# A change to a kernel

A Trainium2 kernel in raw Bass. Each change is traced through the code before it is run; then its result is given, and at the end why.

## The inputs

From the reference program:

~~~python
kernel_name = 'mk_xattn_seq_d4_seqx_r8_a71ed6'
~~~

The reference program's inputs, by name, type and shape:

~~~text
x: float32 [8, 256, 128]
ctx_1024: float32 [8, 256, 128]
mask_1x1xSxS2_ik0: int32 [1, 1, 256, 256]
mask_1x1xSxS2_if1: int32 [1, 1, 256, 256]
L0_xattn_wq_s: float32 [128, 128]
L0_xattn_bq_s: float32 [128]
L0_xattn_wk_s: float32 [128, 128]
L0_xattn_bk_s: float32 [128]
L0_xattn_wv_s: float32 [128, 128]
L0_xattn_bv_s: float32 [128]
L0_xattn_wo_s: float32 [128, 128]
L0_xattn_bo_s: float32 [128]
L0_xattn_wq_c: float32 [128, 128]
L0_xattn_bq_c: float32 [128]
L0_xattn_wk_c: float32 [128, 128]
L0_xattn_bk_c: float32 [128]
L0_xattn_wv_c: float32 [128, 128]
L0_xattn_bv_c: float32 [128]
L0_xattn_wo_c: float32 [128, 128]
L0_xattn_bo_c: float32 [128]
L0_xattn_ff1_w: float32 [128, 512]
L0_xattn_ff1_b: float32 [512]
L0_xattn_ff2_w: float32 [512, 128]
L0_xattn_ff2_b: float32 [128]
L0_xattn_ln1_g: float32 [128]
L0_xattn_ln1_b: float32 [128]
L0_xattn_ln2_g: float32 [128]
L0_xattn_ln2_b: float32 [128]
L0_xattn_ln3_g: float32 [128]
L0_xattn_ln3_b: float32 [128]
L1_xattn_Wq1: float32 [16, 128, 8]
L1_xattn_Wk1: float32 [16, 128, 8]
L1_xattn_Wv1: float32 [16, 128, 8]
L1_xattn_Wq2: float32 [16, 128, 8]
L1_xattn_Wk2: float32 [16, 128, 8]
L1_xattn_Wv2: float32 [16, 128, 8]
L1_xattn_ln1_g: float32 [128]
L1_xattn_ln1_b: float32 [128]
L1_xattn_ln2_g: float32 [128]
L1_xattn_ln2_b: float32 [128]
L1_xattn_ln3_g: float32 [128]
L1_xattn_ln3_b: float32 [128]
L1_xattn_fc1_w: float32 [128, 128]
L1_xattn_fc1_b: float32 [128]
L1_xattn_fc2_w: float32 [128, 128]
L1_xattn_fc2_b: float32 [128]
L2_xattn_e_wq: float32 [128, 128]
L2_xattn_e_wk: float32 [128, 128]
L2_xattn_e_wv: float32 [128, 128]
L2_xattn_e_wm: float32 [128, 128]
L2_xattn_e_w1: float32 [128, 256]
L2_xattn_e_w2: float32 [256, 128]
L2_xattn_e_g1: float32 [128]
L2_xattn_e_b1: float32 [128]
L2_xattn_e_g2: float32 [128]
L2_xattn_e_b2: float32 [128]
L2_xattn_d_wq0: float32 [128, 128]
L2_xattn_d_wk0: float32 [128, 128]
L2_xattn_d_wv0: float32 [128, 128]
L2_xattn_d_wm0: float32 [128, 128]
L2_xattn_d_wq1: float32 [128, 128]
L2_xattn_d_wk1: float32 [128, 128]
L2_xattn_d_wv1: float32 [128, 128]
L2_xattn_d_wm1: float32 [128, 128]
L2_xattn_d_w1: float32 [128, 256]
L2_xattn_d_w2: float32 [256, 128]
L2_xattn_d_g0: float32 [128]
L2_xattn_d_b0: float32 [128]
L2_xattn_d_g1: float32 [128]
L2_xattn_d_b1: float32 [128]
L2_xattn_d_g2: float32 [128]
L2_xattn_d_b2: float32 [128]
L3_xattn_sa_ln_g: float32 [128]
L3_xattn_sa_ln_b: float32 [128]
L3_xattn_sa_in_w: float32 [384, 128]
L3_xattn_sa_in_b: float32 [384]
L3_xattn_sa_out_w: float32 [128, 128]
L3_xattn_sa_out_b: float32 [128]
L3_xattn_ca_q_ln_g: float32 [128]
L3_xattn_ca_q_ln_b: float32 [128]
L3_xattn_ca_kv_ln_g: float32 [128]
L3_xattn_ca_kv_ln_b: float32 [128]
L3_xattn_ca_in_w: float32 [384, 128]
L3_xattn_ca_in_b: float32 [384]
L3_xattn_ca_out_w: float32 [128, 128]
L3_xattn_ca_out_b: float32 [128]
L3_xattn_moe_ln_g: float32 [128]
L3_xattn_moe_ln_b: float32 [128]
L3_xattn_router_w: float32 [8, 128]
L3_xattn_router_b: float32 [8]
L3_xattn_e_fc1_w: float32 [8, 512, 128]
L3_xattn_e_fc1_b: float32 [8, 512]
L3_xattn_e_fc2_w: float32 [8, 128, 512]
L3_xattn_e_fc2_b: float32 [8, 128]
~~~

## The kernel

This version passes the check below. Parts that the changes do not touch are left out, as marked.

~~~python
import concourse.bass as bass
from concourse import mybir
from contextlib import ExitStack
import numpy as np
BATCHES, SEQ, D = 8, 256, 128
HEADS, HD = 16, 8
LHEADS, LHD = 8, 16
EXPERTS, DFF = 8, 512
# ... lines 9 to 15 stand in the diff
LAST_STREAMS = BATCHES // NB - ROUNDS * STREAMS
GROUP = 4
GROUPS = HEADS // GROUP
PV_ROWS = 32
PAIRS = GROUP * NB
P_TILES = 3
TILES = PAIRS // 2
# ... lines 23 to 28 stand in the diff
MATS = [
    [("L0_q", 128), ("L0_k", 128), ("L0_v", 128), ("L0_o", 128), ("L0_cq", 128), ("L0_ck", 128), ("L0_cv", 128),
     ("L0_co", 128), ("L0_f1", 512), ("L0_f2", 512)],
    [("L1_q", 128), ("L1_k", 128), ("L1_v", 128), ("L1_cq", 128), ("L1_ck", 128), ("L1_cv", 128), ("L1_f1", 128),
     ("L1_f2", 128)],
    [("E_q", 128), ("E_k", 128), ("E_v", 128), ("E_m", 128), ("E_f1", 256), ("E_f2", 256),
     ("S_q", 128), ("S_k", 128), ("S_v", 128), ("S_m", 128), ("C_q", 128), ("C_k", 128), ("C_v", 128), ("C_m", 128),
# ... lines 36 to 43 stand in the diff
        ("L3_bq", 1), ("L3_bk", 1), ("L3_bv", 1), ("L3_cbq", 1), ("L3_cbk", 1), ("L3_cbv", 1),
        ("L3_g1", 1), ("L3_b1", 1), ("L3_g2", 1), ("L3_b2", 1), ("L3_gk", 1), ("L3_bkv", 1), ("L3_g3", 1), ("L3_b3", 1),
        ("M_fb1", EXPERTS * DFF // 128)]
# ... lines 47 to 52 left out
LASTS = {
    "load": [("SP", 0.5), ("WAIT", 2.0)], "turn": [("PE", 0.4), ("ACT", 0.5)], "stats": [("DVE", 0.7), ("POOL", 0.9)],
    "normalise": [("DVE", 0.5)], "affine": [("POOL", 1.5)], "plus": [("DVE", 1.2)], "rowmask": [("DVE", 0.7)],
    "qkv": [("PE", 1.4), ("DVE", 1.5), ("DMA", 6.5), ("WAIT", 1.7)], "lengths": [("PE", 0.5), ("DVE", 1.6), ("DMA", 0.6), ("WAIT", 1.7)],
    "maxima": [("PE", 0.45), ("DVE", 1.15)], "neg_split": [("POOL", 0.8)],
    "negatives": [("PE", 0.1), ("ACT", 0.4), ("DMA", 0.6), ("WAIT", 1.7)],
    "exps": [("PE", 0.45), ("ACT", 1.1)], "values": [("PE", 1.05), ("ACT", 0.35)], "out_rows": [("PE", 0.3), ("DVE", 0.4)],
    "out_turn": [("PE", 0.4), ("ACT", 0.5)], "out_product": [("PE", 0.5), ("DVE", 0.8)], "addz": [("DVE", 0.3)],
    "up": [("PE", 1.0), ("ACT", 0.5)], "down": [("PE", 1.0), ("DVE", 0.8)],
    "lin_qkv": [("PE", 1.4), ("DVE", 0.7), ("ACT", 0.6), ("DVE", 0.7)], "lin_kv": [("PE", 0.6), ("DVE", 0.4)],
    "lin_out": [("PE", 0.8), ("DVE", 0.8)], "logits": [("PE", 0.3), ("DVE", 1.0), ("ACT", 0.3)],
# ... lines 64 to 70 stand in the diff
AHEAD = {}
LAG = 30
def hops_of(kind, p):
    hops = LASTS["plus" if kind == "affine" and p["plus"] else kind]
    if kind in ("maxima", "exps") and p["mask"] in (0, 1):
        return [(hops[0][0], 2 * hops[0][1]), *hops[1:]]
    return hops
def lasts(kind, p):
    return sum(t + HOP for _, t in hops_of(kind, p))
def places(entries):
    at, out = 0, {}
    for name, n in entries:
        out[name] = (at, n)
        at += n
    return out, at
MAT_AT, MAT_COLS = places([e for part in MATS for e in part])
PART_ENDS = [sum(n for part in MATS[:i + 1] for _, n in part) for i in range(len(MATS))]
COL_AT, COL_COLS = places(COLS)
ROW_AT, ROW_COLS = places(ROWS)
PART_OF = {name: i for i, part in enumerate(MATS) for name, _ in part}
def uses(kind, p):
    if kind == "turn":
        return {"turned": 1}, [("turned", 1)]
    if kind == "stats":
# ... lines 95 to 142 left out
    if kind == "logits":
        return {"route_read": 1, "gate_diff": 1, "gate_exp": 1}, [("route_read", 1)]
    if kind == "gates":
# ... lines 146 to 151 stand in the diff
        n, w = {}, []
        if p["e"] < EXPERTS:
            n["prob"] = CHUNKS
        if p["e"] >= 1:
            n["expert_mixed"] = 1
            w.append(("expert_mixed", 1))
        return n, w
    if kind == "double":
        return {"doubled": 1}, []
    return {}, []
def stream_steps():
    out = []
    def add(kind, name, needs=None, **p):
        out.append((kind, name, p, needs if needs is not None else [out[-1][1]] if out else []))
    def attention(n, q_from, kv_from, w, bias, mask, lengths, needs, rows=()):
        add("qkv", n, needs, q_from=q_from, kv_from=kv_from, w_names=w, bias=bias, lengths=lengths, mask=mask)
        if lengths:
            add("lengths", f"{n}l")
        before = [f"{n}l"] if lengths else [n]
        for g in range(GROUPS + 4):
            for k in range(TILES):
                if g < GROUPS:
                    add("maxima", f"{n}m{g}/{k}", before, attn=n, g=g, k=k, mask=mask, lengths=lengths)
                    before = [f"{n}m{g}/{k}"]
                    if k == TILES - 2 and g >= 2:
                        before = [*before, f"{n}n{g - 2}"]
                e = g - 2
                if 0 <= e < GROUPS:
                    needs = [f"{n}e{e}/{k - 1}"] if k else [f"{n}n{e}"]
                    former = (e * TILES + k - P_TILES) // TILES
                    if former >= 0:
                        needs.append(f"{n}v{former}")
                    add("exps", f"{n}e{e}/{k}", needs, attn=n, g=e, k=k, mask=mask)
                e = g - 1
                if k == 0 and 0 <= e < GROUPS:
                    add("neg_split", f"{n}s{e}", [f"{n}m{e}/{TILES - 1}"], attn=n, g=e, mask=mask)
                    needs = [f"{n}s{e}"] + [f"{n}e{e - 2}/0"] * (e >= 2) + [f"{n}n{e - 1}"] * (e >= 1)
                    add("negatives", f"{n}n{e}", needs, attn=n, g=e, mask=mask)
            e = g - 4
            if 0 <= e < GROUPS:
                needs = [f"{n}v{e}"] + ([f"{n}r{e - 1}"] if e else list(rows))
                add("out_rows", f"{n}r{e}", needs, attn=n, g=e, mask=mask, lengths=lengths)
            e = g - 3
            if 0 <= e < GROUPS:
                needs = [f"{n}e{e}/{TILES - 1}"] + [f"{n}r{e - 1}"] * (e >= 1) + [f"{n}v{e - 1}"] * (e >= 1)
                add("values", f"{n}v{e}", needs, attn=n, g=e, mask=mask)
    def norm(n, src, needs=None):
        add("stats", f"{n}s", needs, src=src)
        add("normalise", n, src=src)
    def project(n, wo, bv, bo, acc):
        add("out_turn", f"{n}t", [f"a{n[1:]}r{GROUPS - 1}"], bv=bv, of="out_scaled")
# ... lines 203 to 206 left out
    def linear(n, q, kv, w_names, needs, room=(), target=()):
        add("lin_qkv", f"{n}q", needs, q=q, kv=kv, w_names=w_names)
        add("lin_kv", f"{n}k")
        add("lin_out", f"{n}o")
# ... lines 211 to 218 stand in the diff
    add("turn", "h1", src="XH", dst="XT", g=("L0_g1", "L0_b1"), after=("norm", "n0"))
    add("affine", "f0", ["n0"], g="L0_g1", b="L0_b1", dst="X", plus=None)
    attention("a1", "XT", "CT", ("L0_cq", "L0_ck", "L0_cv"), ("L0_cbq", "L0_cbk"), 1, False, ["h1", "c"], ["f0"])
    project("o1", wo="L0_co", bv="L0_cbv", bo="L0_cbo", acc="R")
    norm("n1", "R")
    add("turn", "h2", src="XH", dst="XT", g=("L0_g2", "L0_b2"), after=("norm", "n1"))
    add("affine", "f1", ["n1"], g="L0_g2", b="L0_b2", dst="X", plus=None)
    feed_forward("ff0", "XT", ["h2"], w1="L0_f1", b1="L0_fb1", w2="L0_f2", b2="L0_fb2", chunks=4, mask=None)
    norm("n2", "R", ["ff0", "f1"])
    add("turn", "x1", src="XH", dst="XT", g=("L0_g3", "L0_b3"), after=("norm", "n2"))
    add("affine", "f2", ["n2"], g="L0_g3", b="L0_b3", dst="X", plus=None)
    add("rowmask", "m0", ["f2"], dst="M0", kv=False)
    attention("a2", "XT", "XT", ("L1_q", "L1_k", "L1_v"), (None, None), "causal", True, ["x1"], ["m0"])
    add("addz", "z0", [f"a2r{GROUPS - 1}"])
    norm("n3", "R")
    add("turn", "y1", src="XH", dst="XT", g=("L1_g1", "L1_b1"), after=("norm", "n3"))
    add("affine", "f3", ["n3"], g="L1_g1", b="L1_b1", dst="X", plus=None)
    add("rowmask", "m1", dst="M1", kv=True)
    add("turn", "cm", src="CM", dst="CMT", g=None, after=("rowmask", "m1"))
    attention("a3", "XT", "CMT", ("L1_cq", "L1_ck", "L1_cv"), (None, None), None, True, ["y1", "cm"])
    add("addz", "z1", [f"a3r{GROUPS - 1}"])
    norm("n4", "R")
    add("turn", "y2", src="XH", dst="XT", g=("L1_g2", "L1_b2"), after=("norm", "n4"))
    add("affine", "f4", ["n4"], g="L1_g2", b="L1_b2", dst="X", plus=None)
# ... lines 243 to 247 left out
    linear("le", q="ET", kv="ET", w_names=("E_q", "E_k", "E_v", "E_m"), needs=["e0", "z1"],
           room=["ff1u"], target=["f5"])
# ... lines 250 to 255 left out
    add("affine", "f7", g="E_g2", b="E_b2", dst="CC", plus="CC")
    add("turn", "e2", src="CC", dst="ET", g=None, after=("affine", "f7"))
    linear("ls", q="XT", kv="XT", w_names=("S_q", "S_k", "S_v", "S_m"), needs=["f7", "x2"])
    norm("n8", "R")
    add("affine", "f8", g="D_g0", b="D_b0", dst="X", plus="X")
    add("turn", "d0", src="X", dst="XT", g=None, after=("affine", "f8"))
    linear("lc", q="XT", kv="ET", w_names=("C_q", "C_k", "C_v", "C_m"), needs=["d0", "e2"])
    norm("n9", "R")
    add("affine", "f9", g="D_g1", b="D_b1", dst="X", plus="X")
    add("turn", "d1", src="X", dst="XT", g=None, after=("affine", "f9"))
    feed_forward("ffd", "XT", ["d1"], w1="D_f1", b1=None, w2="D_f2", b2=None, chunks=2, mask=None)
    norm("n10", "R")
    add("affine", "f10", g="D_g2", b="D_b2", dst="X", plus="X")
    norm("n11", "X")
    add("turn", "q3", src="XH", dst="XT", g=("L3_g1", "L3_b1"), after=("norm", "n11"))
    attention("a4", "XT", "XT", ("L3_q", "L3_k", "L3_v"), ("L3_bq", "L3_bk"), None, False, ["q3"])
    norm("n12", "C", ["a4"])
    add("turn", "k3", src="XH", dst="CT", g=("L3_gk", "L3_bkv"), after=("norm", "n12"))
    project("o4", wo="L3_o", bv="L3_bv", bo="L3_bo", acc="X")
    norm("n13", "X", ["o4", "k3"])
    add("turn", "q4", src="XH", dst="XT", g=("L3_g2", "L3_b2"), after=("norm", "n13"))
    attention("a5", "XT", "CT", ("L3_cq", "L3_ck", "L3_cv"), ("L3_cbq", "L3_cbk"), None, False, ["q4", "k3"])
# ... lines 278 to 289 stand in the diff
    def __init__(self, kind, s, name, p, base, end, own, w):
        self.kind, self.s, self.name, self.base, self.end, self.own, self.w = kind, s, name, base, end, own, w
        self.src, self.dst, self.after, self.plus, self.kv = (p.get(n) for n in ("src", "dst", "after", "plus", "kv"))
        self.acc, self.mask, self.b = p.get("acc"), p.get("mask"), p.get("b")
        self.g, self.k = p.get("g"), p.get("k")
        self.attn, self.lengths, self.bias, self.w_names = (p.get(n) for n in ("attn", "lengths", "bias", "w_names"))
        self.q_from, self.kv_from, self.q = (p.get(n) for n in ("q_from", "kv_from", "q"))
        self.wo, self.bv, self.bo, self.of = p.get("wo"), p.get("bv"), p.get("bo"), p.get("of")
# ... lines 298 to 300 left out
def plan(streams):
    entries = stream_steps()
    own_time = {name: lasts(kind, p) for kind, name, p, _ in entries}
    followers = {name: [m for _, m, _, needs in entries if name in needs] for name in own_time}
# ... lines 305 to 309 left out
    done, free, unplaced = {}, {}, [list(entries) for _ in range(streams)]
    banks = {"wide": [0, 0], "maxima": [0, 0], "exps": [0]}
    count, steps, by, released = {}, [], {}, []
    own = [{} for _ in range(streams)]
# ... lines 314 to 320 left out
    while any(unplaced):
        ready = [(s, e) for s in range(streams) for e in unplaced[s] if all((s, n) in done for n in e[3])]
        starts = {(s, e[1]): earliest(s, e[0], e[2], e[3]) for s, e in ready}
        s, (kind, name, p, needs) = min(ready, key=lambda c: (
            starts[c[0], c[1][1]] - URGENCY * (left[c[1][1]] - LAG * c[0]) - AHEAD.get(c[1][0], 0)))
        unplaced[s] = [e for e in unplaced[s] if e[1] != name]
        t, read = starts[s, name], 0
        for engine, duration in hops_of(kind, p):
            if engine != "WAIT":
                t = max(t, free.get(engine, 0))
            t += duration
            if engine != "WAIT":
# ... lines 333 to 340 left out
        elif kind in ("exps", "expert"):
            banks["exps"].append(t - 0.8)
        elif wide:
# ... lines 344 to 347 left out
        st = Step(kind, s, name, p, base, dict(count), dict(own[s]), len(released))
        own[s] |= {what: count[what] for what in n}
        released += [(what, base.get(what, 0) + k) for what, k in wide]
# ... lines 351 to 357 stand in the diff
    x_tok = x.rearrange("n (t p) d -> p n t d", p=128)
    ctx_tok = ctx.rearrange("n (t p) d -> p n t d", p=128)
    out_tok = out.rearrange("n (t p) d -> p n t d", p=128)
    with ExitStack() as stack:
        def sb(name, shape, dt=f32):
            return stack.enter_context(nc.sbuf_tensor(name, shape, dt))
        def psum(name, shape):
            return stack.enter_context(nc.psum_tensor(name, shape, f32))
        def per_stream(name, shape, dt=f32):
            return [sb(f"{name}{s}", shape, dt) for s in range(STREAMS)]
# ... lines 368 to 370 left out
        FC2B = sb("FC2B", [EXPERTS, D])
# ... lines 372 to 376 left out
        expert_no = sb("expert_no", [128, EXPERTS])
# ... lines 378 to 386 left out
        X, C, CC, R, OT = (per_stream(n, [128, TT, D]) for n in ("X", "C", "CC", "R", "OT"))
        XT, CT = per_stream("XT", [128, T]), per_stream("CT", [128, T])
        XH, CM, OF, ET, CMT = R, CC, XT, CT, CT
        BN = per_stream("BN", [128, TT, 6])
        MV = per_stream("MV", [128, TT, 2])
# ... lines 392 to 398 stand in the diff
        QF = per_stream("QF", [128, NB, HEADS])
        LEN, LNAN = per_stream("LEN", [HEADS, NB]), per_stream("LNAN", [HEADS, NB])
        NEG = per_stream("NEG", [128, HEADS * TT])
        HL = per_stream("HL", [128, 2, TT, 2 * GROUP], bf16)
        HF = per_stream("HF", [128, TT, GROUP])
        MT = per_stream("MT", [2 * GROUP, 2, T], bf16)
        P = per_stream("P", [128, P_TILES, 2 * 2 * SEQ])
        OG = per_stream("OG", [128, T])
        RC = per_stream("RC", [128, TT, GROUP])
        LZ = per_stream("LZ", [128, 2, LHEADS])
        LG, MX = per_stream("LG", [128, TT, EXPERTS]), per_stream("MX", [128, TT, 8])
        IX, IXF = per_stream("IX", [128, TT, 8], u32), per_stream("IXF", [128, TT, 2])
        GD, GE, GP, GQ = (per_stream(n, [128, TT]) for n in ("GD", "GE", "GP", "GQ"))
        G, G2 = per_stream("G", [128, TT, EXPERTS]), per_stream("G2", [128, TT, EXPERTS])
        room = [P[s][:, :, :].rearrange("p a k -> p (a k)") for s in range(STREAMS)]
        HB = [r[:, 0:8 * T].rearrange("p (a c t) -> p a c t", a=2, c=4) for r in room]
        LM = [r[:, 4 * T:6 * T].rearrange("p (i t) -> p i t", i=2) for r in room]
        LE = [r[:, 6 * T:8 * T].rearrange("p (i t) -> p i t", i=2) for r in room]
        LQ = [r[:, 8 * T:9 * T] for r in room]
        LK = [r[:, 9 * T:10 * T].rearrange("p (t d) -> p t d", d=D) for r in room]
        LV = [r[:, 10 * T:10 * T + TT * (D + 1)].rearrange("p (t d) -> p t d", d=D + 1) for r in room]
# ... lines 420 to 428 stand in the diff
        ST = [psum(f"ST{i}", [128, 2 * SEQ]) for i in range(2)]
        W = [psum(f"W{i}", [128, 512]) for i in range(2)]
        consts_loaded = nc.alloc_semaphore("consts_loaded")
        pool_consts = nc.alloc_semaphore("pool_consts")
        dve_consts = nc.alloc_semaphore("dve_consts")
        mask_turned = nc.alloc_semaphore("mask_turned")
        mask_copied = nc.alloc_semaphore("mask_copied")
        mats_loaded = [nc.alloc_semaphore(f"mats_loaded{i}") for i in range(len(MATS))]
        sem = {n: nc.alloc_semaphore(n) for n in counted}
        wide_full = nc.alloc_semaphore("wide_full")
        tile_full = nc.alloc_semaphore("tile_full")
# ... lines 440 to 451 stand in the diff
            at, n = MAT_AT[name]
            width = width or n
            return MAT[:, at + chunk * width:at + (chunk + 1) * width]
        def col(name, i=0):
            at = COL_AT[name][0] + i
            return COL[:, at:at + 1]
        def row(name):
            at, n = ROW_AT[name]
            return ROW[:, at:at + n].unsqueeze(1).to_broadcast([128, TT, n])
        def probs(g, pair, first, n):
            at = (pair % 2) * 2 * SEQ + first
            return (g * TILES + pair // 2) % P_TILES, slice(at, at + n)
        def attention_no(st, name):
            return int(name[1:])
        def stack_dmas(st):
            upto = range(attention_no(st, st.attn) + 1)
            return 12 * len(upto) + sum(f"a{n}" in (*WITH_LENGTHS, CLEARS_LENGTHS) for n in upto)
        with nc.Block() as block:
            @block.sync
            def _(sp):
                sp.dma_start(COL[:, :], cols).then_inc(consts_loaded, 16)
                sp.dma_start(mask_in[:, 0, :].rearrange("p (t k) -> p t k", t=QT),
                             mask0.rearrange("(t p) k -> p t k", p=128)).then_inc(consts_loaded, 16)
                sp.dma_start(mask_in[:, 1, :].rearrange("p (t k) -> p t k", t=QT),
                             mask1.rearrange("(t p) k -> p t k", p=128)).then_inc(consts_loaded, 16)
                sp.dma_start(ROW[:, :], rows.partition_broadcast(128)).then_inc(consts_loaded, 16)
                sp.dma_start(FC2B[:, :], fc2_bias).then_inc(consts_loaded, 16)
                for i, end in enumerate(PART_ENDS):
                    at = PART_ENDS[i - 1] if i else 0
                    sp.dma_start(MAT[:, at:end], mats[:, at:end]).then_inc(mats_loaded[i], 16)
                sp.wait_ge(consts_loaded, 80)
            @block.gpsimd
            def _(pool):
                made = [0]
                def link(ins):
                    made[0] += 1
                    ins.then_inc(pool_consts, 1)
                    pool.wait_ge(pool_consts, made[0])
# ... lines 490 to 503 left out
                link(pool.iota(mask_vis[:, 0, 0:EXPERTS].bitcast(i32), pattern=[[1, EXPERTS]], base=0,
# ... lines 505 to 507 left out
                link(pool.tensor_copy(expert_no[:, :], mask_vis[:, 0, 0:EXPERTS].bitcast(i32)))
# ... lines 509 to 511 left out
            def _(dve):
                made = [0]
                def link(ins):
                    made[0] += 1
                    ins.then_inc(dve_consts, 1)
# ... lines 517 to 532 stand in the diff
                dve.wait_ge(consts_loaded, 80)
                dve.tensor_scalar(mask_q[:, :, :, :].rearrange("p m t k -> p m (t k)"), mask_in[:, :, :], 0.0, MASKED,
                                  ALU.is_equal, ALU.mult)
                link(dve.tensor_scalar(mask_vis[:, :, :], mask_in[:, :, :], 0.0, None, ALU.not_equal))
                link(dve.tensor_reduce(mask_any[:, :, :], mask_vis[:, :, :].rearrange("p m (t k) -> p m t k", t=QT),
                                       AX.X, ALU.max))
# ... lines 539 to 549 left out
            def _(pe):
                pe.wait_ge(dve_consts, 100)
                for m in range(2):
                    for kt in range(QT):
                        for qt in range(QT):
                            at = kt * SEQ + qt * 128
                            last = pe.transpose(W[m][:, :].bitcast(bf16)[:, at:at + 128],
                                                mask_q[:, m, qt, kt * 128:(kt + 1) * 128], identb[:, :])
                    last.then_inc(mask_turned, 1)
        def a_round(first_batch, streams):
            steps, by, released, _ = plan(streams)
            with nc.Block() as block:
                @block.sync
                def _(sp):
                    stacks = [0] * STREAMS
                    def load(st):
                        first = first_batch + st.s * NB
                        sp.dma_start(X[st.s][:, :, :].rearrange("p (n t) d -> p n t d", n=NB),
                                     x_tok[:, bass.ds(first, NB), :, :]).then_inc(loaded[st.s], 16)
                        sp.dma_start(C[st.s][:, :, :].rearrange("p (n t) d -> p n t d", n=NB),
# ... lines 570 to 575 stand in the diff
                                (SK, K3, 1, "k_two", (1, 4)), (SK, K3, 2, "k_three", (2,))):
                            sp.wait_ge(sem[what], st.end[what])
                            for r in at:
                                sp.dma_start(stack[s][HD * r:HD * r + HD, :, :], parts[s][:, part, :]) \
                                  .then_inc(stacked[s], 16)
                        if st.name == CLEARS_LENGTHS:
                            sp.dma_start(SK[s][LEN_ROW:LEN_ROW + 1, :, :], no_len[:, :]).then_inc(stacked[s], 16)
# ... lines 583 to 596 stand in the diff
                    def wide(w):
                        if w >= 2:
                            what, value = released[w - 2]
                            pe.wait_ge(sem[what], value)
                        return W[w % 2]
                    def turn(st):
                        s = st.s
                        src = {"X": X, "C": C, "CC": CC, "CM": CM, "XH": XH}[st.src][s]
                        kind = st.after[0]
                        if kind == "load":
                            pe.wait_ge(loaded[s], 32)
                        elif kind == "double":
                            pe.wait_ge(sem["doubled"], st.own["doubled"])
                        elif kind == "pool affine":
                            pe.wait_ge(sem["affined"], st.own["affined"])
                        elif kind == "norm":
                            pe.wait_ge(sem["normed"], st.own["normed"])
                        elif kind == "affine":
# ... lines 615 to 618 left out
                        for t in range(TT):
                            last = pe.transpose(w[:, t * 128:(t + 1) * 128], src[:, t, :], identf[:, :])
                        last.then_inc(wide_full, 1)
                    def qkv(st):
# ... lines 623 to 625 left out
                        pe.wait_ge(mats_loaded[PART_OF[st.w_names[0]]], 16)
# ... lines 627 to 635 left out
                    def lengths(st):
# ... lines 637 to 644 left out
                    def maxima(st):
# ... lines 646 to 650 left out
                        for j in range(2):
                            pair = st.g * PAIRS + 2 * k + j
                            h, b = pair // NB, pair % NB
                            bank = SA[n % 2][:, j * 2 * SEQ:(j + 1) * 2 * SEQ]
                            for qt in range(QT):
# ... lines 656 to 658 left out
                                at = qt * SEQ
# ... lines 660 to 673 left out
                    def exp_scores(st, i):
                        s, g, n = st.s, st.g, st.base.get("prob", 0) + i
                        if n >= 2:
                            pe.wait_ge(sem["prob"], n - 1)
                        pair = g * PAIRS + 2 * st.k + i
                        h, b = pair // NB, pair % NB
                        bank = ST[n % 2]
                        for kt in range(QT):
                            lhs = SK[s][:, h, b * SEQ + kt * 128:b * SEQ + (kt + 1) * 128]
                            first = kt * 128 if st.mask == "causal" else 0
                            at = kt * SEQ
# ... lines 685 to 700 left out
                    def exps(st):
                        s, g = st.s, st.g
                        if st.k == 0:
                            pe.wait_ge(neg_row[s][g % 2], 16 * (attention_no(st, st.attn) * GROUPS // 2 + g // 2 + 1))
                        exp_scores(st, 0)
                        exp_scores(st, 1)
                    def negatives(st):
                        pe.wait_ge(sem["neg_parts"], by[st.s, f"{st.attn}s{st.g}"].end["neg_parts"])
# ... lines 709 to 713 left out
                    def out_rows(st):
                        s, g = st.s, st.g
                        pe.wait_ge(sem["out_copied"], by[s, f"{st.attn}v{g}"].end["out_copied"])
# ... lines 717 to 721 left out
                    def values(st):
                        s, g = st.s, st.g
                        pe.wait_ge(sem["prob"], by[s, f"{st.attn}e{g}/{TILES - 1}"].end["prob"])
# ... lines 725 to 762 left out
                    def up(st):
                        src = {"XT": XT, "ET": ET}[st.x][st.s]
                        pe.wait_ge(sem["turned"], st.own["turned"])
                        pe.wait_ge(mats_loaded[PART_OF[st.w1]], 16)
# ... lines 767 to 772 left out
                    def lin_qkv(st):
# ... lines 774 to 776 left out
                        pe.wait_ge(mats_loaded[PART_OF[st.w_names[0]]], 16)
# ... lines 778 to 791 left out
                    def lin_out(st):
                        s = st.s
                        for b in range(NB):
                            pe.wait_ge(sem["lin_kv"], st.own["lin_kv"] - NB + b + 1)
                            bank = wide(st.w + b)
                            for qt in range(QT):
                                at = (b * QT + qt) * 128
# ... lines 799 to 801 left out
                    def logits(st):
# ... lines 803 to 805 left out
                        for t in range(TT):
                            last = pe.matmul(bank[:, t * EXPERTS:(t + 1) * EXPERTS], XT[s][:, t * 128:(t + 1) * 128],
                                             mat("L3_r"), start=True, stop=True)
                        last.then_inc(wide_full, 1)
                    def gates_turn(st):
# ... lines 811 to 813 left out
                        for t in range(TT):
                            last = pe.transpose(bank[0:EXPERTS, t * 128:(t + 1) * 128], G[s][:, t, :], identf[:, :])
                        last.then_inc(wide_full, 1)
                    def expert_bias(st):
# ... lines 818 to 820 left out
                        for t in range(TT):
                            last = pe.matmul(bank[:, t * 128:(t + 1) * 128], GT[s][:, t * 128:(t + 1) * 128],
                                             FC2B[:, :], start=True, stop=True)
# ... lines 824 to 830 stand in the diff
                        for c in range(CHUNKS):
# ... lines 832 to 845 stand in the diff
                    kinds = {"turn": turn, "qkv": qkv, "lengths": lengths, "maxima": maxima,
                             "negatives": negatives, "exps": exps, "values": values, "out_rows": out_rows,
                             "out_turn": out_turn,
                             "out_product": out_product, "up": up, "down": down, "lin_qkv": lin_qkv, "lin_kv": lin_kv,
                             "lin_out": lin_out, "logits": logits, "gates_turn": gates_turn, "expert_bias": expert_bias,
                             "expert": expert}
                    for st in steps:
                        if st.kind in kinds:
                            kinds[st.kind](st)
                @block.scalar
                def _(act):
# ... lines 857 to 859 left out
                    def turn(st):
                        dst = {"XT": XT, "CT": CT, "CMT": CMT, "ET": ET}[st.dst][st.s]
                        w = wide(st.w)
                        if st.g:
                            act.activation(dst[:, :], w[:, 0:T], ACT.Identity, bias=col(st.g[1]), scale=col(st.g[0])) \
# ... lines 865 to 867 left out
                    def qkv(st):
# ... lines 869 to 875 left out
                    def exps(st):
                        s, g = st.s, st.g
                        for i in range(2):
# ... lines 879 to 881 left out
                            act.activation(P[s][:, *probs(g, 2 * st.k + i, 0, used)], ST[n % 2][:, 0:used], ACT.Exp) \
                               .then_inc(sem["prob"], 1)
                    def negatives(st):
# ... lines 885 to 888 left out
                        act.wait_ge(sem["neg_turned"], st.end["neg_turned"])
                        act.dma_start(SQ[s][MAX_ROW:MAX_ROW + 2, GROUP * g:GROUP * (g + 1), :], MT[s][:, g % 2, :]) \
                           .then_inc(neg_row[s][g % 2], 16)
# ... lines 892 to 900 left out
                    def up(st):
                        for c in range(st.chunks):
                            w = wide(st.w + c)
                            dst = HB[st.s][:, 0, c, :]
                            if st.b1:
                                act.activation(dst, w[:, 0:T], ACT.Relu, bias=col(st.b1, c)).then_inc(sem["hidden"], 1)
# ... lines 907 to 915 left out
                    def logits(st):
                        s = st.s
                        act.wait_ge(sem["gate_diff"], st.end["gate_diff"])
# ... lines 919 to 922 left out
                    def expert(st):
                        if st.e < EXPERTS:
                            for c in range(CHUNKS):
                                n = st.base["prob"] + c
                                act.wait_ge(prob_full, n + 1)
                                act.activation(HB[st.s][:, st.e % 2, c, :], ST[n % 2][:, 0:T], ACT.Gelu,
                                               bias=col("M_fb1", st.e * CHUNKS + c)).then_inc(sem["prob"], 1)
                    kinds = {"turn": turn, "qkv": qkv, "exps": exps, "negatives": negatives, "values": values,
                             "out_turn": out_turn, "up": up,
                             "lin_qkv": lin_qkv, "logits": logits, "gates_turn": gates_turn,
                             "expert": expert}
                    for st in steps:
                        if st.kind in kinds:
                            kinds[st.kind](st)
                @block.gpsimd
                def _(pool):
                    chain = [0]
                    def link(ins):
                        chain[0] += 1
                        ins.then_inc(pool_chain, 1)
                        pool.wait_ge(pool_chain, chain[0])
                    def stats(st):
                        s = st.s
                        pool.wait_ge(sem["variance"], st.end["variance"])
# ... lines 947 to 949 left out
                    def affine(st):
                        if st.plus:
                            return
                        s = st.s
                        pool.wait_ge(sem["normed"], st.own["normed"])
# ... lines 955 to 960 stand in the diff
                        link(pool.tensor_tensor(KR[s][:, :], K32[s][:, :], K3[s][:, 0, :], ALU.subtract))
                        pool.tensor_scalar(K3[s][:, 1, :], KR[s][:, :], 1.0, None, ALU.mult) \
                            .then_inc(sem["k_two"], 1)
                        pool.wait_ge(sem["k_two"], st.end["k_two"])
                        pool.tensor_tensor(K3[s][:, 2, :], KR[s][:, :], K3[s][:, 1, :], ALU.subtract) \
                            .then_inc(sem["k_three"], 1)
                    def neg_split(st):
                        s, g = st.s, st.g
                        pool.wait_ge(sem["stile"], by[s, f"{st.attn}m{g}/{TILES - 1}"].end["stile"])
                        neg = NEG[s][:, g * PAIRS * QT:(g + 1) * PAIRS * QT].rearrange("p (h t) -> p t h", t=TT)
                        src = neg
                        if st.mask in (0, 1):
                            if st.own.get("neg_parts"):
                                pool.wait_ge(sem["neg_parts"], st.own["neg_parts"])
                            src = HF[s][:, :, :]
                            nan = row_nan[:, st.mask, :, :].rearrange("p b t -> p (b t)")
                            link(pool.tensor_tensor(src, neg, nan.unsqueeze(2).to_broadcast([128, TT, GROUP]), ALU.add))
# ... lines 978 to 984 stand in the diff
                @block.vector
                def _(dve):
                    chain = [0]
                    def link(ins):
                        chain[0] += 1
                        ins.then_inc(dve_chain, 1)
                        dve.wait_ge(dve_chain, chain[0])
# ... lines 992 to 1000 left out
                    def double(st):
# ... lines 1002 to 1004 left out
                    def stats(st):
                        s = st.s
                        src = {"R": R, "X": X, "C": C}[st.src][s]
# ... lines 1008 to 1014 left out
                    def normalise(st):
                        s = st.s
                        src = {"R": R, "X": X, "C": C}[st.src][s]
# ... lines 1018 to 1022 left out
                    def affine(st):
# ... lines 1024 to 1033 left out
                    def rowmask(st):
# ... lines 1035 to 1039 left out
                        dve.wait_ge(sem["rowmask"], st.end["rowmask"])
# ... lines 1041 to 1044 left out
                    def qkv(st):
# ... lines 1046 to 1054 left out
                        dve.wait_ge(sem["q_read"], st.end["q_read"])
# ... lines 1056 to 1060 left out
                        dve.tensor_copy(Q3[s][:, 0, :], Q32[s][:, :]).then_inc(sem["q_one"], 1)
                        dve.wait_ge(sem["q_one"], st.end["q_one"])
                        if st.lengths:
                            dve.wait_ge(sem["q_first"], st.end["q_first"])
# ... lines 1065 to 1071 left out
                        dve.wait_ge(sem["k_read"], st.end["k_read"])
                        dve.tensor_copy(K3[s][:, 0, :], K32[s][:, :]).then_inc(sem["k_one"], 1)
                        dve.tensor_copy(Q3[s][:, 1, :], Q32[s][:, :]).then_inc(sem["q_two"], 1)
                        dve.wait_ge(sem["q_two"], st.end["q_two"])
                        dve.tensor_tensor(Q3[s][:, 2, :], Q32[s][:, :], Q3[s][:, 1, :], ALU.subtract) \
                           .then_inc(sem["q_three"], 1)
                    def lengths(st):
# ... lines 1079 to 1082 left out
                        dve.wait_ge(sem["len_read"], st.end["len_read"])
# ... lines 1084 to 1094 left out
                    def maxima(st):
                        s, n = st.s, st.base.get("stile", 0)
                        dve.wait_ge(tile_full, n + 1)
                        at = (st.g * TILES + st.k) * 2 * QT
# ... lines 1099 to 1123 left out
                    def out_product(st):
# ... lines 1125 to 1131 left out
                        dve.wait_ge(sem["out_read"], st.end["out_read"])
# ... lines 1133 to 1139 left out
                    def down(st):
# ... lines 1141 to 1147 left out
                        dve.wait_ge(sem["ff_read"], st.end["ff_read"])
# ... lines 1149 to 1185 left out
                    def logits(st):
# ... lines 1187 to 1189 left out
                        dve.wait_ge(sem["route_read"], st.end["route_read"])
# ... lines 1191 to 1213 left out
                    def expert_bias(st):
                        s = st.s
                        own(st, "gates", "residual")
                        dve.tensor_tensor(X[s][:, :, :], tokens(wide(st.w)), X[s][:, :, :], ALU.add) \
                           .then_inc(sem["expert_mixed"], 1)
                    def expert(st):
# ... lines 1220 to 1228 left out
                        ins.then_inc(sem["expert_mixed"], 1)
                    kinds = {"double": double, "stats": stats, "normalise": normalise, "affine": affine,
# ... lines 1231 to 1250 left out
def _down(w):
    import numpy as np
    return np.transpose(w.reshape(-1, 128, w.shape[1]), (1, 0, 2)).reshape(128, -1)
def kernel(**inputs):
    import numpy as np
    import concourse.bacc as bacc
    from concourse.bass_utils import run_bass_kernel_spmd
    a = {k: np.asarray(v) for k, v in inputs.items()}
    L = [{k[len(f"L{i}_xattn_"):]: v for k, v in a.items() if k.startswith(f"L{i}_xattn_")} for i in range(4)]
    sa, ca = L[3]["sa_in_w"], L[3]["ca_in_w"]
    m = {
        "L0_q": _cols_by_dim(L[0]["wq_s"]), "L0_k": _cols_by_dim(L[0]["wk_s"]), "L0_v": L[0]["wv_s"], "L0_o": L[0]["wo_s"],
# ... lines 1263 to 1265 left out
        "L1_v": np.transpose(L[1]["Wv1"], (1, 0, 2)).reshape(D, D),
        "L1_cq": _by_dim(L[1]["Wq2"]), "L1_ck": _by_dim(L[1]["Wk2"]),
        "L1_cv": np.transpose(L[1]["Wv2"], (1, 0, 2)).reshape(D, D),
# ... lines 1269 to 1272 left out
        "C_q": L[2]["d_wq1"], "C_k": L[2]["d_wk1"], "C_v": L[2]["d_wv1"], "C_m": L[2]["d_wm1"],
        "D_f1": L[2]["d_w1"], "D_f2": _down(L[2]["d_w2"]),
        "L3_q": _cols_by_dim(sa[0:D].T), "L3_k": _cols_by_dim(sa[D:2 * D].T), "L3_v": sa[2 * D:].T,
# ... lines 1276 to 1281 stand in the diff
    sb_, cb_ = L[3]["sa_in_b"], L[3]["ca_in_b"]
    c = {
        "L0_bq": _cols_by_dim(L[0]["bq_s"]), "L0_bk": _cols_by_dim(L[0]["bk_s"]), "L0_bv": L[0]["bv_s"],
# ... lines 1285 to 1290 left out
        "M_fb1": L[3]["e_fc1_b"].reshape(-1),
# ... lines 1292 to 1294 left out
    for i in (0, 1):
        for n in (1, 2, 3):
            for kind in "gb":
                c[f"L{i}_{kind}{n}"] = r[f"L{i}_{kind}{n}"] = L[i][f"ln{n}_{kind}"]
    for kind in "gb":
        for n in (1, 2):
            r[f"E_{kind}{n}"] = L[2][f"e_{kind}{n}"]
        for n in (0, 1, 2):
            r[f"D_{kind}{n}"] = L[2][f"d_{kind}{n}"]
    arrays = {
# ... lines 1305 to 1310 stand in the diff
    }
    arrays = {k: np.ascontiguousarray(v) for k, v in arrays.items()}
    nc = bacc.Bacc("TRN2", target_bir_lowering=False, num_devices=1)
    args = [nc.dram_tensor(f"in_{k}", v.shape, mybir.dt.from_np(v.dtype), kind="ExternalInput").ap()
            for k, v in arrays.items()]
    out = nc.dram_tensor("out", (BATCHES, SEQ, D), mybir.dt.float32, kind="ExternalOutput").ap()
    build(nc, *args, out)
    got = run_bass_kernel_spmd(nc, [{f"in_{k}": v for k, v in arrays.items()}], core_ids=[0])
    return got.results[0]["out"]
~~~

## The check

Each version is built for the chip and then run in the instruction-level simulator with its race detector on. The run must end, and the outputs must be finite and agree with the reference within bounds. A version can fail by a data race, a semaphore race, a deadlock, NaN or inf, wrong values, a read of memory that it has not written, or a refusal by the build. The simulator fills memory that was never written with NaN and refuses most reads of bytes that still belong to an earlier tile.

## Change 1, to the kernel above

~~~diff
--- before.py
+++ after.py
@@ -9,7 +9,7 @@
 CHUNKS = DFF // 128
 QT = SEQ // 128
 NB = 1
-STREAMS = 3
+STREAMS = 4
 T = NB * SEQ
 TT = NB * QT
 ROUNDS = BATCHES // (NB * STREAMS)
@@ -23,6 +23,7 @@
 EPS = 1e-5
 MASKED = -1e30
 HUGE = 3e38
+TWO_ONES = float(np.array([0x3F803F80], np.uint32).view(np.float32)[0])
 ATTN_SCALE = 1.0 / float(np.sqrt(HD))
 SPLIT_ROWS, LEN_ROW, MAX_ROW = 48, 64, 96
 WITH_LENGTHS, CLEARS_LENGTHS = ("a2", "a3"), "a4"
@@ -36,8 +37,8 @@
      ("D_f1", 256), ("D_f2", 256)],
     [("L3_q", 128), ("L3_k", 128), ("L3_v", 128), ("L3_o", 128), ("L3_cq", 128), ("L3_ck", 128), ("L3_cv", 128),
      ("L3_co", 128), ("L3_r", 8)],
-    [("M_f1", EXPERTS * DFF), ("M_f2", EXPERTS * DFF)],
 ]
+EXPERT_MATS = ("M_f1", "M_f2")
 COLS = [("L0_bq", 1), ("L0_bk", 1), ("L0_bv", 1), ("L0_cbq", 1), ("L0_cbk", 1), ("L0_cbv", 1), ("L0_fb1", 4),
         ("L0_g1", 1), ("L0_b1", 1), ("L0_g2", 1), ("L0_b2", 1), ("L0_g3", 1), ("L0_b3", 1),
         ("L1_g1", 1), ("L1_b1", 1), ("L1_g2", 1), ("L1_b2", 1), ("L1_g3", 1), ("L1_b3", 1), ("L1_fb1", 1),
@@ -64,7 +65,7 @@
     "gates": [("DVE", 1.2)],
     "gates_turn": [("PE", 0.3), ("ACT", 0.5)], "expert_bias": [("PE", 0.5), ("DVE", 0.4)],
     "expert": [("PE", 3.6), ("DVE", 0.5)], "store": [],
-    "double": [("DVE", 0.4)],
+    "double": [("DVE", 0.4)], "restore": [("POOL", 3.0)], "fetch": [("WAIT", 3.0)],
 }
 HOP = 0.15
 URGENCY = 0.003
@@ -146,6 +147,8 @@
         return {"gates": 1}, []
     if kind == "gates_turn":
         return {"gates_turned": 1}, [("gates_turned", 1)]
+    if kind == "restore":
+        return {"restored": 1}, []
     if kind == "expert_bias":
         return {"expert_mixed": 1}, [("expert_mixed", 1)]
     if kind == "expert":
@@ -211,8 +214,9 @@
         add("out_turn", f"{n}t", [f"{n}o", *room], bv=None, of="lin_out")
         add("out_product", n, [f"{n}t", *target], wo=w_names[3], bo=None, acc=None)
     add("load", "load")
-    add("turn", "x", src="X", dst="XT", g=None, after=("load",))
-    attention("a0", "XT", "XT", ("L0_q", "L0_k", "L0_v"), ("L0_bq", "L0_bk"), 0, False, ["x"])
+    add("restore", "clean", ["load"])
+    add("turn", "x", ["load"], src="X", dst="XT", g=None, after=("load",))
+    attention("a0", "XT", "XT", ("L0_q", "L0_k", "L0_v"), ("L0_bq", "L0_bk"), 0, False, ["x", "clean"])
     add("turn", "c", ["x"], src="C", dst="CT", g=None, after=("load",))
     project("o0", wo="L0_o", bv="L0_bv", bo="L0_bo", acc="R")
     norm("n0", "R")
@@ -278,12 +282,16 @@
     project("o5", wo="L3_co", bv="L3_cbv", bo="L3_cbo", acc="X")
     norm("n14", "X")
     add("turn", "h3", src="XH", dst="XT", g=("L3_g3", "L3_b3"), after=("norm", "n14"))
-    add("logits", "r")
+    add("fetch", "fetch0", [f"a5e{GROUPS - 1}/{TILES - 1}"], e=0)
+    add("fetch", "fetch1", ["fetch0"], e=1)
+    add("logits", "r", ["h3"])
     add("gates", "g")
     add("gates_turn", "gt")
     add("expert_bias", "bias")
     for e in range(EXPERTS + 1):
-        add("expert", f"mix{e}", e=e)
+        if e >= 2:
+            add("fetch", f"fetch{e}", [f"mix{e - 2}"], e=e)
+        add("expert", f"mix{e}", [f"mix{e - 1}" if e else "bias", f"fetch{e}"], e=e)
     add("store", "store")
     return out
 class Step:
@@ -351,7 +359,7 @@
         steps.append(st)
         by[s, name] = st
     return steps, by, released, sorted(count)
-def build(nc, x, ctx, mask0, mask1, mats, cols, rows, fc2_bias, out):
+def build(nc, x, ctx, mask0, mask1, mats, expert_mats, cols, rows, fc2_bias, out):
     f32, bf16, i32, u32 = mybir.dt.float32, mybir.dt.bfloat16, mybir.dt.int32, mybir.dt.uint32
     ALU, ACT, AX = mybir.AluOpType, mybir.ActivationFunctionType, mybir.AxisListType
     counted = plan(1)[3]
@@ -392,7 +400,6 @@
         RS = per_stream("RS", [128, TT])
         AM = per_stream("AM", [128, TT])
         M0, M1 = per_stream("M0", [128, TT]), per_stream("M1", [128, TT])
-        Q3, K3 = per_stream("Q3", [128, 3, T], bf16), per_stream("K3", [128, 3, T], bf16)
         SQ, SK = per_stream("SQ", [128, HEADS, T], bf16), per_stream("SK", [128, HEADS, T], bf16)
         V_COLS = HEADS * (HD + 1)
         V = per_stream("V", [128, TT, V_COLS + PV_ROWS])
@@ -420,9 +427,13 @@
         KVB = [r[:, 12 * T - NB * (D + LHEADS):12 * T].rearrange("p (b d) -> p b d", b=NB) for r in room]
         GT = [r[0:EXPERTS, 8 * T:9 * T] for r in room]
         Q32, K32 = [r[:, T:2 * T] for r in room], [r[:, 2 * T:3 * T] for r in room]
+        Q3, K3 = ([r[:, at:at + 3 * T // 2].bitcast(bf16).rearrange("p (i t) -> p i t", i=3) for r in room]
+                  for at in (5 * T, 13 * T // 2))
         KR = [r[:, 4 * T:5 * T] for r in room]
         LB = [r[0:HEADS, 3 * T:4 * T].bitcast(bf16)[:, 0:T] for r in room]
         NZ = [r[0:HEADS, 0:T].rearrange("p (b k) -> p b k", b=NB) for r in room]
+        expert_room = [SQ[s][:, :, :].rearrange("p h t -> p (h t)").bitcast(f32)[:, 0:4 * DFF].rearrange(
+            "p (m e k) -> p m e k", m=2, e=2) for s in range(STREAMS)]
         mask_in = room[0][:, 0:2 * QT * SEQ].rearrange("p (m k) -> p m k", m=2).bitcast(i32)
         mask_vis = room[0][:, 2 * QT * SEQ:4 * QT * SEQ].rearrange("p (m k) -> p m k", m=2)
         SA = [psum(f"SA{i}", [128, 4 * SEQ]) for i in range(2)]
@@ -440,12 +451,13 @@
         prob_full = nc.alloc_semaphore("prob_full")
         dve_chain = nc.alloc_semaphore("dve_chain")
         pool_chain = nc.alloc_semaphore("pool_chain")
+        fetched = [[nc.alloc_semaphore(f"fetched{s}_{i}") for i in range(2)] for s in range(STREAMS)]
         loaded = [nc.alloc_semaphore(f"loaded{s}") for s in range(STREAMS)]
         stacked = [nc.alloc_semaphore(f"stacked{s}") for s in range(STREAMS)]
         neg_row = [[nc.alloc_semaphore(f"neg_row{s}_{i}") for i in range(2)] for s in range(STREAMS)]
         stored = nc.alloc_semaphore("stored")
         of_round = [*sem.values(), wide_full, tile_full, prob_full, dve_chain, pool_chain, *loaded, *stacked,
-                    *(h for pair in neg_row for h in pair), stored]
+                    *(h for pair in (*neg_row, *fetched) for h in pair), stored]
         numbers = [h.num for h in of_round]
         assert sorted(numbers) == list(range(min(numbers), max(numbers) + 1))
         def mat(name, chunk=0, width=None):
@@ -517,16 +529,13 @@
                     dve.wait_ge(dve_consts, made[0])
                 def pairs(ap):
                     return ap.rearrange("p h t -> p (h t)").bitcast(f32)
-                two_ones = float(np.array([0x3F803F80], np.uint32).view(np.float32)[0])
                 for s in range(STREAMS):
-                    dve.memset(pairs(SQ[s][:, :, :]), 0.0)
                     dve.memset(pairs(SK[s][:, :, :]), 0.0)
                     dve.memset(V[s][:, :, :], 0.0)
                 dve.memset(no_len[:, :], 0.0)
                 link(dve.memset(minus_half[:, :], -0.5))
                 for s in range(STREAMS):
-                    dve.memset(pairs(SQ[s][LEN_ROW:LEN_ROW + 1, :, :]), two_ones)
-                    dve.memset(pairs(SK[s][MAX_ROW:MAX_ROW + 2, :, :]), two_ones)
+                    dve.memset(pairs(SK[s][MAX_ROW:MAX_ROW + 2, :, :]), TWO_ONES)
                     dve.memset(V[s][:, :, 0:V_COLS].rearrange("p t (h d) -> p t h d", d=HD + 1)[:, :, :, HD:HD + 1], 1.0)
                 dve.wait_ge(pool_consts, 100)
                 dve.tensor_reduce(head_mask[:, :], identf[:, :].rearrange("p (d h) -> p h d", h=HEADS), AX.X, ALU.add)
@@ -570,6 +579,8 @@
                                      ctx_tok[:, bass.ds(first, NB), :, :]).then_inc(loaded[st.s], 16)
                     def qkv(st):
                         s = st.s
+                        if st.name == "a0":
+                            sp.wait_ge(sem["restored"], st.own["restored"])
                         for stack, parts, part, what, at in (
                                 (SQ, Q3, 0, "q_one", (0, 1, 2)), (SK, K3, 0, "k_one", (0, 3, 5)),
                                 (SQ, Q3, 1, "q_two", (3, 4)), (SQ, Q3, 2, "q_three", (5,)),
@@ -583,14 +594,26 @@
                     def lengths(st):
                         sp.wait_ge(sem["len_row"], st.end["len_row"])
                         sp.dma_start(SK[st.s][LEN_ROW:LEN_ROW + 1, :, :], LB[st.s][:, :]).then_inc(stacked[st.s], 16)
+                    def fetch(st):
+                        s, e = st.s, st.e
+                        if e < 2:
+                            sp.wait_ge(sem["prob"], by[s, f"a5e{GROUPS - 1}/{TILES - 1}"].end["prob"])
+                        elif e == 2:
+                            sp.wait_ge(sem["prob"], by[s, "mix0"].end["prob"])
+                        else:
+                            sp.wait_ge(sem["expert_mixed"], by[s, f"mix{e - 2}"].end["expert_mixed"])
+                        for m, n in ((0, e), (1, e - 1)):
+                            if 0 <= n < EXPERTS:
+                                sp.dma_start(expert_room[s][:, m, n % 2, :], expert_mats[:, m, n, :]) \
+                                  .then_inc(fetched[s][e % 2], 16)
                     def store(st):
                         sp.wait_ge(sem["expert_mixed"], st.own["expert_mixed"])
                         first = first_batch + st.s * NB
                         sp.dma_start(out_tok[:, bass.ds(first, NB), :, :],
                                      X[st.s][:, :, :].rearrange("p (n t) d -> p n t d", n=NB)).then_inc(stored, 16)
                     for st in steps:
-                        if st.kind in ("load", "qkv", "lengths", "store"):
-                            {"load": load, "qkv": qkv, "lengths": lengths, "store": store}[st.kind](st)
+                        if st.kind in ("load", "qkv", "lengths", "fetch", "store"):
+                            {"load": load, "qkv": qkv, "lengths": lengths, "fetch": fetch, "store": store}[st.kind](st)
                     sp.wait_ge(stored, 16 * streams)
                 @block.tensor
                 def _(pe):
@@ -824,7 +847,7 @@
                         last.then_inc(wide_full, 1)
                     def expert(st):
                         s, w, e = st.s, st.w, st.e
-                        pe.wait_ge(mats_loaded[PART_OF["M_f1"]], 16)
+                        pe.wait_ge(fetched[s][e % 2], 16 * sum((n < EXPERTS) + (n >= 1) for n in range(e % 2, e + 1, 2)))
                         if e >= 1:
                             pe.wait_ge(sem["prob"], st.own["prob"])
                             bank = wide(w)
@@ -832,14 +855,14 @@
                             if e < EXPERTS:
                                 n = st.base["prob"] + c
                                 pe.wait_ge(sem["prob"], n - 1)
-                                pe.matmul(ST[n % 2][:, 0:T], mat("M_f1", e * CHUNKS + c, 128), XT[s][:, :],
+                                pe.matmul(ST[n % 2][:, 0:T], expert_room[s][:, 0, e % 2, c * 128:(c + 1) * 128], XT[s][:, :],
                                           start=True, stop=True).then_inc(prob_full, 1)
                             if e >= 1:
                                 for i in range(c * TT, (c + 1) * TT):
                                     t, d = i // CHUNKS, i % CHUNKS
                                     last = pe.matmul(bank[:, t * 128:(t + 1) * 128],
                                                      HB[s][:, (e - 1) % 2, d, t * 128:(t + 1) * 128],
-                                                     mat("M_f2", (e - 1) * CHUNKS + d, 128),
+                                                     expert_room[s][:, 1, (e - 1) % 2, d * 128:(d + 1) * 128],
                                                      start=(d == 0), stop=(d == CHUNKS - 1), skip_group_check=True)
                         if e >= 1:
                             last.then_inc(wide_full, 1)
@@ -955,6 +978,10 @@
                         link(pool.tensor_tensor(X[s][:, :, :], XH[s][:, :, :], row(st.g), ALU.mult))
                         pool.tensor_tensor(X[s][:, :, :], X[s][:, :, :], row(st.b), ALU.add) \
                             .then_inc(sem["affined"], 1)
+                    def restore(st):
+                        rows = SQ[st.s][32:128, :, :].rearrange("p h t -> p (h t)").bitcast(f32)
+                        link(pool.memset(rows, 0.0))
+                        pool.memset(rows[LEN_ROW - 32:LEN_ROW - 31, :], TWO_ONES).then_inc(sem["restored"], 1)
                     def qkv(st):
                         s = st.s
                         pool.wait_ge(sem["k_one"], st.end["k_one"])
@@ -978,7 +1005,7 @@
                         high, low = HL[s][:, g % 2, :, 0:GROUP], HL[s][:, g % 2, :, GROUP:2 * GROUP]
                         link(pool.tensor_scalar(high, src, 1.0, None, ALU.mult))
                         pool.tensor_tensor(low, src, high, ALU.subtract).then_inc(sem["neg_parts"], 1)
-                    kinds = {"stats": stats, "affine": affine, "qkv": qkv, "neg_split": neg_split}
+                    kinds = {"stats": stats, "affine": affine, "restore": restore, "qkv": qkv, "neg_split": neg_split}
                     for st in steps:
                         if st.kind in kinds:
                             kinds[st.kind](st)
@@ -1276,6 +1303,8 @@
         "L3_o": L[3]["sa_out_w"].T,
         "L3_cq": _cols_by_dim(ca[0:D].T), "L3_ck": _cols_by_dim(ca[D:2 * D].T), "L3_cv": ca[2 * D:].T,
         "L3_co": L[3]["ca_out_w"].T, "L3_r": L[3]["router_w"].T,
+    }
+    experts = {
         "M_f1": np.transpose(L[3]["e_fc1_w"], (2, 0, 1)).reshape(D, -1),
         "M_f2": np.transpose(L[3]["e_fc2_w"].reshape(EXPERTS, D, DFF // 128, 128), (3, 0, 2, 1)).reshape(128, -1),
     }
@@ -1305,6 +1334,7 @@
         "x": a["x"], "ctx": a["ctx_1024"],
         "mask0": a["mask_1x1xSxS2_ik0"].reshape(SEQ, SEQ), "mask1": a["mask_1x1xSxS2_if1"].reshape(SEQ, SEQ),
         "mats": np.concatenate([m[n] for n in MAT_AT], axis=1),
+        "expert_mats": np.stack([experts[n].reshape(128, EXPERTS, DFF) for n in EXPERT_MATS], axis=1),
         "cols": np.concatenate([c[n].reshape(-1, 128) for n in COL_AT], axis=0).T,
         "rows": np.concatenate([r[n] for n in ROW_AT]),
         "fc2_bias": L[3]["e_fc2_b"],
~~~

### Trace

1. The hunks, in order.
   - `STREAMS` goes 3 → 4, so every `per_stream` buffer and the `loaded`, `stacked` and `neg_row` semaphores gain a copy.
   - `TWO_ONES` becomes a module constant.
   - `M_f1` and `M_f2` leave `MATS` (8192 fp32 columns). `EXPERT_MATS` is added.
   - `LASTS` gains `restore` and `fetch`, and `uses` gives `{"restored": 1}`.
   - `stream_steps` gains `clean` before `a0`, `fetch0..8`, and explicit needs for `x`, `r` and `mix*`.
   - `build` takes `expert_mats`.
   - `Q3`/`K3` leave their own tensors and become bf16 views of `P`. `expert_room` is an fp32 view of `SQ`.
   - `fetched[s][2]` is allocated and joins `of_round`.
   - The setup memsets of `SQ` go.
   - SP waits `restored` at `a0` and gains `fetch`.
   - PE `expert` waits `fetched` and reads `expert_room`.
   - Pool gains `restore`.
   - The host packs `expert_mats`.

2. Rounds. `ROUNDS = 8 // 4 = 2` and `LAST_STREAMS = 8 - 2*4 = 0`; formerly 2 and 2. The caller of `a_round` is left out. If it were called with `streams=0`, the visible `while any(unplaced)` ends at once and SP waits `stored >= 0`. Nothing printed fails there.

3. Space, bytes per partition.
   - Freed: 8192·4 = 32768 from MAT, and 3 × 3072 = 9216 from the old `Q3`/`K3`, together 41984.
   - A fourth stream adds 5120 (X, C, CC, R, OT), 2048 (XT, CT), 16384 (SQ, SK), 2·176·4 = 1408 (V), 12288 (P), 1024 (OG), 1024 (MT) and some hundreds of small ones, about 39.8 KB.
   - The sum does not grow by what is printed. Thirteen semaphores are added and one `mats_loaded` goes. The full count of semaphores is not printed.

4. Does the `of_round` assertion hold? `fetched` is allocated between `pool_chain` and `loaded`, and its eight handles are put in the list, so the numbers stay contiguous. `restored` enters through `counted = plan(1)[3]`.

5. Planner. `fetch` has only a `WAIT` hop, which the loop allows, and `uses` returns `{}, []`. After `h3` come the fetches, and `logits` names `["h3"]` itself. `gates` then defaults to `r`. In the loop `mix0` needs `bias` and `fetch0`, `mix5` needs `mix4` and `fetch5`, and `store` defaults to `mix8`. Chain intact.

6. Shapes. `SQ` holds 16·256 bf16 = 8192 bytes = 2048 fp32 = 4·512, which is (m=2, e=2, k=512). Host: `M_f1` reshapes to [128, 8, 512], and columns `c*128` equal the old `e*CHUNKS + c` chunk. `M_f2` is laid out (k, e, d, out), so `d*128` matches. `np.stack(axis=1)` gives [128, 2, 8, 512], indexed `[:, m, n, :]`. The dictionary order matches `build`'s arguments.

7. Fetch counts.
   - fetch0 loads only (0,0): `fetched[0]` = 16. PE at e=0 waits 16·(1+0) = 16.
   - fetch1 loads (0,1),(1,0): `fetched[1]` = 32, and the wait is 32.
   - fetch2 brings `fetched[0]` to 48; the sum over n=0,2 is 1+2 = 3, so 48.
   - fetch7 brings `fetched[1]` to 128; the sum over n=1,3,5,7 is 8, so 128.
   - fetch8 loads (1,7) only: 16·(1+2+2+2+1) = 128, and the wait is 128.
   Can a later fetch fill an earlier count? fetch2 is issued only after `mix0`'s `prob`, past PE's wait for 16. fetch3 follows `mix1`'s `expert_mixed`, past the wait for 32. Each wait takes the whole total, as the Trainium skill's DMA page asks: only the full increment means the data landed.

8. Overwrites by fetch.
   - fetch e writes m=0 slot e%2, last read by `mix{e-2}`, and m=1 slot (e-1)%2, which held expert e-3, also read by `mix{e-2}`.
   - For e=2, m=1 slot 1 has no earlier expert, and m=0 slot 0 is freed by `by[s, "mix0"].end["prob"]`, whose last Gelu follows the last up product.
   - For e=5 the wait is `mix3`'s `expert_mixed`. That addition follows `wide_full` from the last matmul, and the last up product stands before it in PE order. The skill's tensor page says matmuls complete in program order.
   - e=8 waits on `mix6`, which closes the last trip.

9. fetch0 over live `SQ`? It waits the `prob` end of `a5e3/7`, an ACT exp made after PE's last read of `SQ` as `exp_scores`. The maxima reads precede through m3 → s3 → n3 → e3. The ACT DMAs into rows 96 and 97 are awaited by `neg_row` at k==0 of each group, g=2 and g=3 being the last of each parity. Nothing is left in flight.

10. Deadlock on SP? SP is one queue in plan order, and each new wait names an earlier step. `fetch{e}` needs `mix{e-2}`, and PE's `mix{e}` comes after `fetch{e}`. Both walk one topological list, so no cycle is formed.

11. `Q3`/`K3` in `P`. With T=256, `Q3` is 5T..6.5T and `K3` 6.5T..8T. Beside them in `qkv` and `lengths` stand NZ 0..T, Q32 T..2T, K32 2T..3T, LB 3T..4T and KR 4T..5T: disjoint. The slice is 384 fp32 = 768 bf16 = 3·256.
    - Do exps overwrite them while the stack DMAs read? Twelve DMAs (6 SQ, 6 SK) increment `stacked`, matching `stack_dmas`. The PE wait itself, near line 646, is left out; the score matmuls need that data, and ACT reaches `P` only after `prob_full`.
    - Are earlier users done? Before `a1`, `a0v3` read `P`, and the DVE product and norm of `o0` follow it. Before `a2`, `ff0` is ended by `ff_read`. Before `a4`, `ffd` and the linears end in DVE norms. The expert use of `HB` is last in a round.

12. Who writes `SQ` before its first read? Stack DMAs write rows 8r..8r+7 for r=0..5, rows 0–47. `restore` zeroes 32–127, then puts ones in 64 (index 32 of the slice). Rows 48–63, 65–95 and 98–127 are therefore zero; 96 and 97 come later by ACT. No row is left NaN, nor holds expert weights in round 2.

13. Order around `restore`. `link` makes the second Pool memset wait for the first; the GPSIMD page asks for such a wait only where a Pool instruction reads partitions that a different core wrote. SP waits `st.own["restored"]` in `a0`, set since `a0` needs `clean`; the overlap on rows 32–47 is thus ordered. PE comes after `stacked`. The next round's restore runs only after this round's Block has ended; its reset lines are left out.

14. Is `pool.memset` on partitions 32..127 legal? It is SBUF, fp32-aligned, dim 0 steps one row, and the start is a quadrant boundary. It covers 96 partitions from a start at 32. The Trainium skill does not say how many partitions an engine access may cover from that start, and no printed line shows another such access. This stays open and carries the main risk.

15. Removed setup lines. The two `SQ` memsets carried no `link`, so `made` keeps its numbering. The `SK` row memset still follows `link(minus_half)`. `PART_OF["M_f1"]` has no printed reader left.

16. Weighing. Counts, slot reuse, aliasing and order close on printed lines. The riskiest new access is the reuse of `SQ` for weights. It is closed by the `prob` and `expert_mixed` waits in `fetch`, and on the way back by `sp.wait_ge(sem["restored"], ...)`. The 96-partition memset could bring a refusal by the build, which would be met first. As no printed line shows a failure, the forecast is a pass with a real share left for that refusal.

Verdict before the run: it passes the check (chance of passing: 60 in 100).

### Result

The version was refused by the build.

~~~text
AssertionError: Memset output 0 (SQ0) accesses 96 partitions starting at partition 32; an SBUF/PSUM operand of a non-DMA instruction must start at partition 0 (up to 128 partitions), 64 (up to 64) or 32 or 96 (up to 32)
  line 1269, in build: a_round(rnd * (STREAMS * NB), STREAMS)
  line 960, in a_round: @block.gpsimd
  line 1011, in _: kinds[st.kind](st)
  line 983, in restore: link(pool.memset(rows, 0.0))
~~~

## Trying a fix

Step 14 found it: `pool.memset(rows, 0.0)` in `restore` is the message's access to `SQ0`, 96 partitions from 32 where 32 are allowed. A start at 0 allows 128, and SP's `restored` wait already orders rows 0–47, so one whole clear suffices; the ones row's index follows.

~~~diff
--- before.py
+++ after.py
@@ -980,7 +980,7 @@
                             .then_inc(sem["affined"], 1)
                     def restore(st):
-                        rows = SQ[st.s][32:128, :, :].rearrange("p h t -> p (h t)").bitcast(f32)
+                        rows = SQ[st.s][:, :, :].rearrange("p h t -> p (h t)").bitcast(f32)
                         link(pool.memset(rows, 0.0))
-                        pool.memset(rows[LEN_ROW - 32:LEN_ROW - 31, :], TWO_ONES).then_inc(sem["restored"], 1)
+                        pool.memset(rows[LEN_ROW:LEN_ROW + 1, :], TWO_ONES).then_inc(sem["restored"], 1)
                     def qkv(st):
                         s = st.s
~~~

The clear starts at partition 0 and the ones row at 64, both permitted starts. The clear now also touches rows 0–31, but SP issues no stack DMA of `a0` before `restored`, so the data lands afterwards. No count or space changes. The remaining risk is a fault that the refusal hid: the `P` views, the fetches over `SQ`, or the omitted lines around a last round of zero streams. Chance of passing: 81 in 100.

The patched version failed with a data race.

~~~text
RaceCondition: Serialization hazard (Pool instruction with Q7 core 0 writing SBUF partitions 64-79 then Pool instruction with Q7 core 4 writing SBUF partitions 64-79): the earlier instruction is Pool instruction #25 and engine Pool is only synchronized with Pool instructions through #24 when the current instruction issues; two Q7 cores both reading, or both writing, the same 16 SBUF partitions at the same time can corrupt data and hang the Pool engine (seen on trn2 hardware). Make the Pool engine wait for the earlier instruction's completion before it issues the current one.
Earlier instruction:
I-9251 :  PL Memset wait:S[pool_chain]>=1 out=[dt.float32@SQ0_set+131072:[[2048, 1], [1, 2048]]] mode=Const constant=1065369472  update:S[restored]++1
Current instruction:
I-9252 :  PL Memset out=[dt.float32@SQ1_set:[[2048, 128], [1, 2048]]] mode=Const constant=0  update:S[pool_chain]++1
~~~

### A second try, on top of the first

The refusal is gone and the first cause stands; a second fault that it hid now shows, which the first patch left in place. The earlier instruction, I-9251, is stream 0's ones memset on `SQ0`: one partition at offset 131072, row 64, so its cores are counted from 64 and core 0 writes 64–79. The current one, I-9252, is stream 1's clear of `SQ1` from partition 0, where core 4 serves 64–79. `link` waits only before the ones memset, through #24; nothing on Pool waits for #25, whose increment goes to `restored`. The change's `.then_inc(sem["restored"], 1)` without a Pool wait set this off. Different tensors do not help, since the partitions are shared. Pool has to wait for this memset before whatever comes next; waiting inside `restore` covers every stream and every following kind.

~~~diff
--- before.py
+++ after.py
@@ -983,4 +983,5 @@
                         link(pool.memset(rows, 0.0))
                         pool.memset(rows[LEN_ROW:LEN_ROW + 1, :], TWO_ONES).then_inc(sem["restored"], 1)
+                        pool.wait_ge(sem["restored"], st.end["restored"])
                     def qkv(st):
                         s = st.s
~~~

`st.end["restored"]` is the count after this step, and only Pool raises it, so the wait is met by the memset just before it and cannot deadlock. It separates every ones memset from the next Pool instruction; the other printed Pool instructions of a round start at partition 0. No increment or space is added. Faults later in the round, in the `P` views, the fetches or the omitted end of the rounds, may still be hidden. Chance of passing: 82 in 100.

The patched version passed the check.

The patched version passed the check; it was not run on a chip. The runs bear out both faults, and the patch cures them while keeping every part of the change. The clear of rows 0–31 goes beyond need, since the stack DMAs fill them. The new wait was not run with the old slice, and the printed lines show no other place to mend.

## Why change 1 failed

The deciding rule is the build's, for a non-DMA operand in SBUF or PSUM: the start partition limits the extent. Before the change, DVE cleared all of `SQ[s]` from partition 0, so the rule was met.

A second fault lay behind the refusal. Before the change DVE set the ones row too, and the printed Pool instructions of a round start at partition 0, so each core kept its own partitions.

On a chip. The build refuses this version, so no program exists and nothing reaches a chip.

The trace in hindsight. Step 14 stood at the right line and left it open. It counted the 96 partitions, called the start "a quadrant boundary", and gave no limit for the extent. Step 16 then forecast a pass, so a legal start was allowed to stand in for a legal extent.

The printed code gave a hint. Its compute operands on part of the partitions are short for their start: `SK[s][MAX_ROW:MAX_ROW + 2, :, :]` has 2 rows from 96, and the removed `SQ[s][LEN_ROW:LEN_ROW + 1, :, :]` has 1 from 64.

Step 13 is where the second fault was missed. It took up the order between the two memsets but did not count cores or look at what follows the second. From start 32, row 64 is offset 32, served by core 2; in the one-row memset it is served by core 0. The `link` between them is therefore needed, and so is a wait after the second, because the next Pool instruction may serve partitions 64–79 with another core. The patched version supplies it. Step 16 is false where it says that order closes on printed lines: nothing printed holds the next Pool instruction behind the ones memset, and the PE wait that step 11 rests on is left out.

Step 9 names `a5e3/7`, which does not exist: `TILES = PAIRS // 2` is 2, so the last exps step that `fetch0` waits for is `a5e3/1`. Its ordering argument stands with that name. The sums in steps 3 and 7 hold on recount.

To carry over. When a change slices partitions for a compute instruction, check the extent against the start: up to 128 from 0, 64 from 64, and 32 from 32 or 96. A start on a multiple of 32 is not enough. On Pool, also count the Q7 cores from each operand's start, and compare them with every Pool instruction, before or after, that no completion wait separates from it, the next stream's included.
